# A change to a kernel

A Trainium2 kernel in raw Bass. Each change is traced through the code before it is run; then its result is given, and at the end why.

## The inputs

The reference program's inputs, by name, type and shape:

~~~text
x: float32 [10000, 512]
src: int32 [20000]
dst: int32 [20000]
L0_gnn_W1: float32 [512, 1024]
L0_gnn_att_src1: float32 [4, 256]
L0_gnn_att_dst1: float32 [4, 256]
L0_gnn_b1: float32 [1024]
L0_gnn_W2: float32 [1024, 1024]
L0_gnn_att_src2: float32 [4, 256]
L0_gnn_att_dst2: float32 [4, 256]
L0_gnn_b2: float32 [1024]
L0_gnn_fcW: float32 [1024, 512]
L0_gnn_fcb: float32 [512]
L0_ffn_gate_w: float32 [1, 512, 8]
L0_ffn_experts: float32 [8, 512, 512]
~~~

## The kernel

This version passes the check below. Parts that the changes do not touch are left out, as marked.

~~~python
from contextlib import ExitStack
import concourse.bass as bass
from concourse import mybir
F32 = mybir.dt.float32
F32R = mybir.dt.float32r
BF16 = mybir.dt.bfloat16
I32 = mybir.dt.int32
ALU = mybir.AluOpType
ACT = mybir.ActivationFunctionType
AX = mybir.AxisListType.X
P = 128
N = 10000
E = 20000
D = 512
HEADS, HID = 4, 256
H = HEADS * HID
KD, KH = D // P, H // P
NT = (N + P - 1) // P
LAST = N - (NT - 1) * P
# ... lines 20 to 25 left out
C0, C1 = 128, 32
SLOPE = 0.2
BIG = 1e30
EXPERTS = 8
# ... lines 30 to 41 left out
    def early(self, lag):
        return isinstance(self.n, int) and self.n < lag
def steps(eng, body, before, after=0, tiles=NT):
# ... lines 45 to 56 left out
def gnn_ffn_kernel(nc, x, src, dst, W1, att_src1, att_dst1, b1, W2, att_src2, att_dst2, b2, fcW, fcb,
                   gate_w, experts, out):
    ctx = ExitStack()
    with ctx:
        def sb(name, shape, dt=F32):
            return ctx.enter_context(nc.sbuf_tensor(name, shape, dt))
        def sem(name):
            return ctx.enter_context(nc.semaphore(name))
# ... lines 65 to 70 left out
        ps = [ctx.enter_context(nc.psum_tensor(f"ps{n}", [P, 1024], F32)) for n in range(4)]
        ident = sb("ident", [P, P])
        ones = sb("ones", [P, P])
        before = sb("before", [P, P])
        tile_base = sb("tile_base", [P, TT])
        node_id = sb("node_id", [P, TT])
        iota = sb("iota", [P, P])
# ... lines 78 to 85 stand in the diff
            return gat_weights.enter_context(nc.sbuf_tensor(name, shape, dt))
        wA_hi = sbw("wA_hi", [P, KD * H], F32R)
        wA_lo = sbw("wA_lo", [P, KD * H], F32R)
        wB_hi = sbw("wB_hi", [P, KH * H], F32R)
        wB_lo = sbw("wB_lo", [P, KH * H], F32R)
        early = ExitStack()
# ... lines 92 to 135 left out
        w_in = [sem("w_in0"), sem("w_in1")]
        w_hi_done = sem("w_hi_done")
        w_lo_done = sem("w_lo_done")
# ... lines 139 to 163 left out
        def sbg(name, shape, dt=F32):
            return gat.enter_context(nc.sbuf_tensor(name, shape, dt))
# ... lines 166 to 172 left out
        near_h = [sbg(f"near_h{c}", [P, 2, H]) for c in range(2)]
        diag = [sbg("diag0", [P, HEADS, C0]), sbg("diag1", [P, HEADS, C1])]
# ... lines 175 to 193 stand in the diff
        act_lo = sbg("act_lo", [P, H], F32R)
        result = sbg("result", [P, 2, H])
        bias_row = sbg("bias_row", [P, H])
        m_ix = sbg("m_ix", [P, 2], I32)
        m_row = sbg("m_row", [P, P, 2], I32)
# ... lines 199 to 208 left out
        x_h = sbg("x_h", [P, H])
        x_hot_t = sbg("x_hot_t", [P, P])
        x_hot = sbg("x_hot", [P, P])
# ... lines 212 to 218 stand in the diff
        xT = sbg("xT", [P, D])
# ... lines 220 to 228 stand in the diff
                def s(name):
                    return sem(f"{name}_{n}")
# ... lines 231 to 235 left out
                self.diag_ready = s("diag_ready")
                self.spread = s("spread")
# ... lines 238 to 243 stand in the diff
                self.denom_read = s("denom_read")
                self.gathered_ready = s("gathered_ready")
# ... lines 246 to 268 left out
        x_again_got = sem("x_again_got")
        x_plus_ready = sem("x_plus_ready")
        var_ready = sem("var_ready")
# ... lines 272 to 353 left out
        W_PIECES = [(W1, 0, p) for p in range(2)] + [(W2, 1, p) for p in range(4)]
        def w_view(w, piece):
            return w.rearrange("(k p) n -> p k n", p=P)[:, 2 * piece:2 * piece + 2, :]
        def more_chunks(eng, t, body):
            count = eng.value_load(table[0:1, 1, bass.ds(t.n, 1)], min_val=0, max_val=E // P + 1)
            with eng.If(count > 0):
                before_it = eng.value_load(table[0:1, 2, bass.ds(t.n, 1)], min_val=0, max_val=E // P + 1)
                with eng.Fori(0, count) as j:
                    body(before_it + j, j)
        @block.sync
        def _(sp):
# ... lines 365 to 368 left out
            for n, (w, layer, piece) in enumerate(W_PIECES):
                if n >= 2:
                    sp.wait_ge(w_hi_done, n - 1)
                    sp.wait_ge(w_lo_done, n - 1)
                sp.dma_start(stage[:, n % 2, :].rearrange("p (k n) -> p k n", k=2), w_view(w, piece)).then_inc(w_in[n % 2], 16)
                if piece == 0:
                    if layer == 1:
                        sp.wait_ge(w_lo_done, 2)
                    for m, a in enumerate(((att_src1, att_dst1), (att_src2, att_dst2))[layer]):
                        sp.dma_start(att_vec[:, m, :], a.rearrange("(o h) c -> o (h c)", o=1).to_broadcast((P, H))).then_inc(att_in[layer], 16)
            def store_h1(t):
# ... lines 380 to 383 left out
                sp.dma_start(h_rows[0][bass.ds(t.n * P, P), :], h_out[:, t.s, :]).then_inc(h1_stored[t.s], 16)
            def load_x(t):
# ... lines 386 to 389 left out
                rows = P if not (isinstance(t.n, int) and t.n == NT - 1) else LAST
                sp.dma_start(x_in[0:rows, t.s, :], x[bass.ds(t.n * P, rows), :]).then_inc(x_got[t.s], 16)
# ... lines 392 to 395 left out
            sp.dma_start(att_rows[0].rearrange("(t p) a -> p t a", p=P), att[0][:, 0:NT, :]).then_inc(att_stored, 16)
            for n in range(2):
                sp.wait_ge(h1_stored[n], 16 * ((NT + 1 - n) // 2))
            sp.wait_ge(att_stored, 16)
            sp.sem_inc(phase, 1)
# ... lines 401 to 413 stand in the diff
                    if t is None:
                        return
                    first = sp.value_load(table[0:1, 0, bass.ds(t.n, 1)], min_val=0, max_val=E)
                    if not t.early(2):
                        sp.wait_ge(L.max_ready, t.n - 1)
                    rows = packed[bass.ds(first, 2 * P), :]
                    sp.dma_start(ix[:, t.s, :, :], rows.rearrange("(c p) w -> p c w", p=P)).then_inc(L.listed[t.s], 16)
                    sp.dma_start(dst_row[:, t.s, :, :].rearrange("p e w -> p (e w)"),
                                 packed[bass.ds(first, C0 + C1), :].rearrange("(o e) w -> o (e w)", o=1).to_broadcast((P, 2 * (C0 + C1)))).then_inc(L.listed[t.s], 16)
                def own_rows(t):
                    if t is None:
                        return
                    if not t.early(2):
                        sp.wait_ge(L.gathered_ready, t.n - 1)
                    sp.dma_start(own[:, t.s, :], h_rows[n][bass.ds(t.n * P, P), :]).then_inc(L.own_got[t.s], 16)
                def x_rows(t):
# ... lines 430 to 440 stand in the diff
                    def body(v, j):
                        first = sp.value_load(table[0:1, 0, bass.ds(t.n, 1)], min_val=0, max_val=E)
                        start = nc.s_assert_within(first + j * P + (C0 + C1), 0, E + P, skip_runtime_bounds_check_because="a tile's chunks end at most a chunk past the last edge")
                        rows = packed[bass.ds(start, P), :]
                        sp.wait_ge(used, v + 1)
                        sp.dma_start(to[0][:], rows).then_inc(listed, 16)
                        sp.dma_start(to[1][:].rearrange("p e w -> p (e w)"),
                                     rows.rearrange("(o e) w -> o (e w)", o=1).to_broadcast((P, 2 * P))).then_inc(listed, 16)
                    more_chunks(sp, t, body)
                def store(t):
                    if t is None:
                        return
                    if n == 0:
                        sp.wait_ge(L.copied, 2 * (t.n + 1))
                        sp.dma_start(h_rows[1][bass.ds(t.n * P, P), :], result[:, t.s, :]).then_inc(L.stored[t.s], 16)
                    else:
                        sp.wait_ge(xn2_ready, t.n + 1)
                        rows = P if not (isinstance(t.n, int) and t.n == NT - 1) else LAST
# ... lines 459 to 468 stand in the diff
                for m in range(2):
                    sp.wait_ge(L.stored[m], 16 * (n + 1) * ((NT + 1 - m) // 2))
                if n == 0:
                    sp.wait_ge(L.extra_read, NT)
                    sp.dma_start(att_rows[1].rearrange("(t p) a -> p t a", p=P), att[1][:, 0:NT, :]).then_inc(att_stored, 16)
# ... lines 474 to 485 left out
        def _(pool):
# ... lines 487 to 510 left out
            def scatter(k, c, wait):
# ... lines 512 to 515 left out
                pool.tensor_copy(pos_col[:, slot, :], e_pos[:, bass.ds(2 * k + c, 1)]).then_inc(col_copied, 1)
                pool.tensor_copy(row_col[:, slot, :], e_row[:, bass.ds(2 * k + c, 1), :].rearrange("p o w -> p (o w)")).then_inc(col_copied, 1)
# ... lines 518 to 532 left out
            for m in range(2):
                pool.memset(near_h[m][:], 0.0)
            pool.memset(near_att[:], 0.0)
            pool.memset(hot_t[:], 0.0)
            pool.memset(m_att[:], 0.0)
# ... lines 538 to 544 stand in the diff
                def fetch(to, rows_of, index, got):
                    pool.indirect_dma_start(out=to, out_offset=None, in_=rows_of,
                                            in_offset=bass.IndirectOffsetOnAxis(ap=index, axis=0),
                                            bounds_check=nodes_end, oob_is_err=False).then_inc(got, 16)
                def spread_diag(to, terms, rows):
                    one = ident[0:rows, 0:to.shape[2]].rearrange("p (o e) -> p o e", o=1).to_broadcast((rows, HEADS, to.shape[2]))
                    return pool.tensor_tensor(to[0:rows, :, :], one, terms.rearrange("p (h o) -> p h o", o=1).to_broadcast((rows, HEADS, to.shape[2])), ALU.mult)
                def gathers(t):
                    if t is None:
                        return
                    if not t.early(2):
                        pool.wait_ge(L.msg_ready, t.n - 1)
                        pool.sem_inc(passed, 1)
                    pool.wait_ge(L.src_ready, t.n + 1)
                    pool.sem_inc(passed, 1)
                    fetch(near_att[:, t.s, 0, :], att_rows[n], src_ok[:, t.s, 0, :], L.att_got[t.s])
                    fetch(near_att[0:C1, t.s, 1, :], att_rows[n], src_ok[0:C1, t.s, 1, :], L.att_got[t.s])
                    fetch(near_h[0][:, t.s, :], h_rows[n], src_ok[:, t.s, 0, :], L.h_got[t.s])
                    fetch(near_h[1][0:C1, t.s, :], h_rows[n], src_ok[0:C1, t.s, 1, :], L.h_got[t.s])
                def diagonals(t):
                    if t is None:
                        return
                    pool.wait_ge(L.att_got[t.s], 32 * (t.h + 1))
                    if not t.early(1):
                        pool.wait_ge(L.spread, t.n)
                    pool.sem_inc(passed, 1)
                    spread_diag(diag[0], near_att[:, t.s, 0, 0:HEADS], C0)
                    spread_diag(diag[1], near_att[0:C1, t.s, 1, 0:HEADS], C1)
                    pool.sem_inc(passed, 1)
                    pool.engine_nop().then_inc(L.diag_ready, 1)
                def own_messages(t):
# ... lines 576 to 582 stand in the diff
                    pool.tensor_tensor(own_msg[:].rearrange("p (h c) -> p h c", h=HEADS), own[:, t.s, :].rearrange("p (h c) -> p h c", h=HEADS),
                                       weight_own[:, t.s, :].rearrange("p (h o) -> p h o", o=1).to_broadcast((P, HEADS, HID)), ALU.mult).then_inc(L.own_ready, 1)
                def m_body(v, j):
# ... lines 586 to 596 left out
                def plus(t):
# ... lines 598 to 609 stand in the diff
                    pool.wait_ge(var_ready, t.n + 1)
# ... lines 611 to 625 stand in the diff
            gat_layer(0, layers[0])
# ... lines 627 to 640 left out
            for e in range(EXPERTS):
                pool.wait_ge(ew_hi_done, e + 1)
                pool.tensor_tensor(ew_lo[:, e, :, :], ew_in[:, e % 2, :, :], ew_hi[:, e, :, :].bitcast(F32), ALU.subtract).then_inc(ew_lo_done, 1)
# ... lines 644 to 656 left out
            def add(t):
                if t is None:
                    return
                pool.wait_ge(y_ready, t.n + 1)
                pool.wait_ge(add_ready, t.n + 1)
                if not t.early(1):
                    pool.wait_ge(added, 16 * t.n)
                pool.sem_inc(passed, 1)
                pool.indirect_dma_start(out=out, out_offset=bass.IndirectOffsetOnAxis(ap=add_at[:, t.s, :], axis=0),
                                        in_=y_tok[:, t.s, :], in_offset=None, bounds_check=tokens_end, oob_is_err=True,
                                        compute_op=ALU.add).then_inc(added, 16)
# ... lines 668 to 672 left out
        def _(act):
            for n, (w, layer, piece) in enumerate(W_PIECES):
                act.wait_ge(w_in[n % 2], 16 * (n // 2 + 1))
                hi = (wA_hi, wB_hi)[layer]
                act.activation(hi[:, piece * 2048:(piece + 1) * 2048], stage[:, n % 2, :], ACT.Copy).then_inc(w_hi_done, 1)
# ... lines 678 to 683 left out
            def high(t):
# ... lines 685 to 689 left out
                act.activation(xT_hi[:, t.s, :], ps[1][:, t.s * 512:t.s * 512 + 512], ACT.Copy).then_inc(xhi_ready, 1)
            def left(t):
# ... lines 692 to 696 left out
                act.activation(h_out[:, t.s, 0:512], ps[2 * t.s][:, 0:512], ACT.Copy).then_inc(h1_left, 1)
# ... lines 698 to 701 left out
            steps(act, step, 2, 1)
# ... lines 703 to 710 stand in the diff
                        act.activation(to[0:rows, m * HID:(m + 1) * HID], h[0:rows, m * HID:(m + 1) * HID], ACT.Copy, scale=w[0:rows, m:m + 1])
# ... lines 712 to 724 left out
                def copy_out(t, half):
                    if t is None or n == 1:
                        return
                    act.wait_ge((L.first_done, L.second_done)[half], t.n + 1)
                    if half == 0 and not t.early(2):
                        act.wait_ge(L.stored[t.s], 16 * t.h)
                    act.activation(result[:, t.s, half * 512:half * 512 + 512], ps[0][:, half * 512:half * 512 + 512], ACT.Copy).then_inc(L.copied, 1)
                def messages(t):
                    if t is None:
                        return
                    act.wait_ge(L.e_ready, t.n + 1)
                    act.wait_ge(L.h_got[t.s], 32 * (t.h + 1))
                    if not t.early(1):
                        act.wait_ge(L.summed, t.n)
                    act.activation(weight_own[:, t.s, :], e_own[:, t.s, :], ACT.Exp)
                    for c in range(2):
# ... lines 741 to 749 stand in the diff
                    act.wait_ge(xn2_turned, t.n + 1)
                    if not t.early(1):
# ... lines 752 to 763 stand in the diff
                act.wait_ge(phase, 10 + 5 * n)
# ... lines 765 to 769 left out
            def split(e):
                act.wait_ge(ew_got[e % 2], 16 * (e // 2 + 1))
                act.activation(ew_hi[:, e, :, :], ew_in[:, e % 2, :, :], ACT.Copy).then_inc(ew_hi_done, 1)
# ... lines 773 to 787 left out
            def high(t):
# ... lines 789 to 793 left out
                act.activation(tT_hi[:, t.s, :], ps[1][:, t.s * 512:t.s * 512 + 512], ACT.Copy).then_inc(tok_hi, 1)
            def scale(t):
# ... lines 796 to 803 left out
                act.activation(y_tok[:, t.s, :], ps[2 * t.s][:, 0:512], ACT.Copy, scale=factor[:, bass.ds(t.n, 1), :].rearrange("p o w -> p (o w)")).then_inc(y_ready, 1)
# ... lines 805 to 809 left out
        def _(pe):
# ... lines 811 to 830 left out
            def products(t):
# ... lines 832 to 837 left out
                if t.early(1):
                    pe.wait_ge(w_lo_done, 2)
                    pe.wait_ge(w_hi_done, 2)
                o = ps[2 * t.s]
                for half in range(2):
                    for k in range(KD):
                        w = slice(k * H + half * 512, k * H + half * 512 + 512)
                        a = slice(k * P, (k + 1) * P)
                        cols = o[:, half * 512:half * 512 + 512]
# ... lines 847 to 849 left out
                cols = ps[3][:, 512:520]
# ... lines 851 to 865 left out
            pe.matmul(ps[3][:, 512:512 + TT], ones[:], other_count[:], start=True, stop=True).then_inc(parts_summed, 1)
# ... lines 867 to 874 stand in the diff
                pe.sem_inc(L.x_used, 1)
                def turn(t):
                    if t is None:
                        return
                    pe.wait_ge(L.gathered_ready, t.n + 1)
                    if not t.early(1):
                        pe.wait_ge(L.lo_ready, t.n)
# ... lines 882 to 916 stand in the diff
                    def m_body(v, j):
                        pe.wait_ge(L.m_diag_ready, v + 1)
                        pe.matmul(ps[3][:, 0:512], ones[:], m_diag[:].rearrange("p h e -> p (h e)"), start=True, stop=True).then_inc(L.m_spread, 1)
                    more_chunks(pe, t, m_body)
                def at_edges(t):
# ... lines 922 to 927 stand in the diff
                def product(t, part, after):
                    if t is None:
                        return
                    if part == 0:
                        pe.wait_ge(L.lo_ready, t.n + 1)
                        if not t.early(1):
                            pe.wait_ge(L.copied, 2 * t.n if n == 0 else t.n)
                    blocks = range(KH) if n == 0 else range(part * KH // 2, (part + 1) * KH // 2)
                    half = part if n == 0 else 0
                    cols = ps[0][:, half * 512:half * 512 + 512]
# ... lines 938 to 943 left out
                    if n == 0 and part == 1:
                        if after is not None:
                            pe.wait_ge(L.e_ready, after.n + 1)
                        else:
                            pe.wait_ge(L.denom_read, NT)
# ... lines 949 to 963 left out
                def gate_product(t, after):
# ... lines 965 to 967 left out
                    if after is not None:
                        pe.wait_ge(L.e_ready, after.n + 1)
                    else:
                        pe.wait_ge(L.denom_read, NT)
                    if not t.early(1):
                        pe.wait_ge(L.extra_read, t.n)
                    for k in range(KD):
                        mm = pe.matmul(ps[3][:, 544:552], xT[:, k * P:(k + 1) * P], gate_cols[:, k, :], start=(k == 0), stop=(k == KD - 1))
# ... lines 976 to 983 stand in the diff
                    gate_turn(s(-1))
# ... lines 985 to 1034 left out
            def product(t):
# ... lines 1036 to 1041 left out
                cols = ps[2 * t.s][:, 0:512]
# ... lines 1043 to 1054 left out
        def _(dve):
# ... lines 1056 to 1077 left out
            for n, (w, layer, piece) in enumerate(W_PIECES):
                hi, lo = ((wA_hi, wA_lo), (wB_hi, wB_lo))[layer]
                cols = slice(piece * 2048, (piece + 1) * 2048)
                dve.wait_ge(w_in[n % 2], 16 * (n // 2 + 1))
# ... lines 1082 to 1093 left out
                dve.wait_ge(w_hi_done, n + 1)
                dve.tensor_tensor(lo[:, cols], stage[:, n % 2, :], hi[:, cols].bitcast(F32), ALU.subtract)
                dve.drain().then_inc(w_lo_done, 1)
# ... lines 1097 to 1114 left out
            def normalise(t):
# ... lines 1116 to 1130 left out
                dve.tensor_scalar(x_norm[:, t.s, :], x_in[:, t.s, :], ln_mv[:, t.s, 0:1], ln_rstd[:, t.s, 0:1],
                                  ALU.subtract, ALU.mult).then_inc(xn_ready, 1)
            def low(t):
# ... lines 1134 to 1136 left out
                dve.tensor_tensor(xT_lo[:, t.s, :], ps[1][:, t.s * 512:t.s * 512 + 512], xT_hi[:, t.s, :].bitcast(F32),
                                  ALU.subtract).then_inc(xlo_ready, 1)
# ... lines 1139 to 1171 left out
            dve.tensor_tensor(table[:, 2, :], loops_scan[:], loops_f[:], ALU.subtract)
            dve.drain().then_inc(table_done, 1)
# ... lines 1174 to 1181 stand in the diff
                dve.sem_inc(L.m_used, 1)
                dve.wait_ge(bias_in, 16 * (n + 1))
                def low(t):
# ... lines 1185 to 1187 left out
                    dve.scalar_tensor_tensor(act_lo[:], ps[1][:], 0.0, act_hi[:].bitcast(F32), ALU.max, ALU.subtract).then_inc(L.lo_ready, 1)
                def leaky(to, a):
                    dve.scalar_tensor_tensor(to, a, SLOPE, a, ALU.mult, ALU.max)
                def sources(t):
                    if t is None:
                        return
                    dve.wait_ge(L.listed[t.s], 32 * (t.h + 1))
                    dve.tensor_scalar(at_tile[:, t.s, :], ix[:, t.s, :, :].bitcast(F32)[:, :, 1], tile_base[:, bass.ds(t.n, 1)], None, ALU.subtract)
                    dve.drain()
                    dve.tensor_scalar(off_tile[:, t.s, :], at_tile[:, t.s, :], float(P), float(NOWHERE), ALU.is_ge, ALU.mult)
# ... lines 1198 to 1203 stand in the diff
                    dve.tensor_scalar(hot[:, t.s, :], iota[:], at_tile[:, t.s, 0:1], None, ALU.is_equal)
                    dve.tensor_scalar(hot1[0:C1, t.s, :], iota[0:C1, :], at_tile[0:C1, t.s, 1:2], None, ALU.is_equal)
                    dve.tensor_scalar(hot_t[:, 0:C0 + C1], dst_row[:, t.s, :, :].bitcast(F32)[:, :, 1], node_id[:, bass.ds(t.n, 1)], None, ALU.is_equal)
                    dve.drain()
                    dve.tensor_scalar(miss[:], hot_t[:, 0:C0 + C1], 1.0, BIG, ALU.subtract, ALU.mult)
                    dve.drain()
                def highest(t):
                    if t is None:
                        return
                    dve.wait_ge(L.spread, t.n + 1)
# ... lines 1214 to 1220 stand in the diff
                    dve.tensor_tensor(top[:], top[:], mine[:, 0:HEADS], ALU.max)
                    dve.drain()
                    def m_body(v, j):
                        dve.wait_ge(L.m_listed, 32 * (v + 1))
                        dve.tensor_scalar(m_small[:, 0:1], m_ix[:].bitcast(F32)[:, 1:2], tile_base[:, bass.ds(t.n, 1)], None, ALU.subtract)
                        dve.tensor_scalar(m_miss[:], m_row[:].bitcast(F32)[:, :, 1], node_id[:, bass.ds(t.n, 1)], None, ALU.is_equal)
                        dve.drain()
                        dve.tensor_scalar(m_small[:, 1:2], m_small[:, 0:1], float(P), float(NOWHERE), ALU.is_ge, ALU.mult)
                        dve.tensor_scalar(m_miss[:], m_miss[:], 1.0, BIG, ALU.subtract, ALU.mult)
                        dve.drain()
                        dve.tensor_tensor(m_src[:], m_ix[:, 0:1], m_small[:, 1:2], ALU.add).then_inc(L.m_src_ready, 1)
                        dve.wait_ge(L.m_spread, v + 1)
                        dve.tensor_tensor(seen[:, :, 0:P], ps[3][:, 0:512].rearrange("p (h e) -> p h e", h=HEADS),
                                          m_miss[:].rearrange("p (o e) -> p o e", o=1).to_broadcast((P, HEADS, P)), ALU.add)
                        dve.drain()
                        dve.tensor_reduce(m_top[:], seen[:, :, 0:P], AX, ALU.max)
                        dve.drain()
                        dve.tensor_tensor(top[:], top[:], m_top[:], ALU.max)
                        dve.drain().then_inc(L.m_used, 1)
                    more_chunks(dve, t, m_body)
                    dve.tensor_tensor(e_own[:, t.s, :], mine[:, 0:HEADS], mine[:, HEADS:2 * HEADS], ALU.add)
                    dve.tensor_tensor(top[:], top[:], mine[:, HEADS:2 * HEADS], ALU.add)
                    dve.tensor_copy(maxima[:, HEADS:2 * HEADS], mine[:, HEADS:2 * HEADS])
                    dve.drain()
                    leaky(maxima[:, 0:HEADS], top[:])
                    leaky(e_own[:, t.s, :], e_own[:, t.s, :])
                    dve.drain()
                    dve.tensor_tensor(e_own[:, t.s, :], e_own[:, t.s, :], maxima[:, 0:HEADS], ALU.subtract)
                    dve.drain().then_inc(L.max_ready, 1)
                def exponents(t):
# ... lines 1251 to 1264 stand in the diff
                        dve.tensor_scalar(x_small[:, 0:1], x_ix[:].bitcast(F32)[:, 1:2], tile_base[:, bass.ds(t.n, 1)], None, ALU.subtract)
                        dve.tensor_scalar(x_hot_t[:], x_row[:].bitcast(F32)[:, :, 1], node_id[:, bass.ds(t.n, 1)], None, ALU.is_equal)
                        dve.drain()
                        dve.tensor_scalar(x_hot[:], iota[:], x_small[:, 0:1], None, ALU.is_equal)
# ... lines 1269 to 1273 left out
                        dve.wait_ge(L.x_at_edges, v + 1)
# ... lines 1275 to 1279 left out
                        dve.tensor_tensor(x_e[:], x_e[:], ps[3][:, 0:HEADS], ALU.subtract).then_inc(L.x_e_ready, 1)
                    return x_body
                def denominators(t):
                    if t is None:
                        return
                    dve.wait_ge(L.summed, t.n + 1)
                    dve.scalar_tensor_tensor(denom[:], ps[3][:, 512:512 + HEADS], 1e-16, weight_own[:, t.s, :], ALU.add, ALU.add).then_inc(L.denom_read, 1)
                def gather(t):
                    if t is None:
                        return
# ... lines 1290 to 1302 stand in the diff
                        return
                    dve.wait_ge(L.second_done, t.n + 1)
                    dve.tensor_copy(att[1][:, bass.ds(t.n, 1), :].rearrange("p o a -> p (o a)"), ps[3][:, 536:544]).then_inc(L.extra_read, 1)
                def gate_terms(t):
# ... lines 1307 to 1309 left out
                    dve.tensor_copy(gates[:, bass.ds(t.n, 1), :].rearrange("p o a -> p (o a)"), ps[3][:, 544:552]).then_inc(L.extra_read, 1)
                def residual(t):
# ... lines 1312 to 1314 left out
                    dve.wait_ge(x_plus_ready, t.n + 1)
# ... lines 1316 to 1318 left out
                    dve.tensor_tensor(result[:, t.s, 0:D], ps[0][:, 0:D], x_plus[:], ALU.add).then_inc(L.copied, 1)
                def moments(t):
                    if t is None or n == 0:
                        return
                    dve.drain()
                    dve.bn_stats(ln2[:, 0:6], result[:, t.s, 0:D])
                    dve.drain()
                    dve.bn_aggr(ln2[:, 6:8], ln2[:, 0:6])
                    dve.drain()
                    dve.tensor_scalar(ln2[:, 8:9], ln2[:, 7:8], EPS_LN, None, ALU.add).then_inc(var_ready, 1)
                def normalise2(t):
# ... lines 1330 to 1340 left out
                    dve.tensor_scalar(result[:, t.s, D:2 * D], result[:, t.s, 0:D], ln2[:, 6:7], ln2[:, 11:12], ALU.subtract, ALU.mult)
                    dve.drain().then_inc(xn2_ready, 1)
                def step(s):
# ... lines 1344 to 1360 stand in the diff
            gat_layer(0, layers[0])
            gat_layer(1, layers[1])
            dve.wait_ge(consts, 3)
            dve.tensor_scalar(work[:], gates[:], GATE_MIN, None, ALU.max)
# ... lines 1365 to 1375 left out
            for i in range(SINKHORN_ITERS):
# ... lines 1377 to 1384 left out
                dve.tensor_tensor(work[:], logp[:], by_expert(col_a[:]), ALU.subtract).then_inc(to_log, 1)
# ... lines 1386 to 1394 left out
                dve.tensor_tensor(work[:], logp[:], by_token(row_a[:]), ALU.subtract).then_inc(to_log, 1)
# ... lines 1396 to 1500 left out
            def fetch_index(t):
# ... lines 1502 to 1505 left out
                dve.tensor_copy(fetch_at[:, t.s, :], token[:, bass.ds(t.n, 1), :].rearrange("p o w -> p (o w)")).then_inc(fetch_ready, 1)
            def add_index(t):
# ... lines 1508 to 1511 left out
                dve.tensor_copy(add_at[:, t.s, :], token[:, bass.ds(t.n, 1), :].rearrange("p o w -> p (o w)")).then_inc(add_ready, 1)
            def low(t):
# ... lines 1514 to 1516 left out
                dve.tensor_tensor(tT_lo[:, t.s, :], ps[1][:, t.s * 512:t.s * 512 + 512], tT_hi[:, t.s, :].bitcast(F32), ALU.subtract).then_inc(tok_lo, 1)
# ... lines 1518 to 1543 left out
~~~

## The check

Each version is built for the chip and then run in the instruction-level simulator with its race detector on. The run must end, and the outputs must be finite and agree with the reference within bounds. A version can fail by a data race, a semaphore race, a deadlock, NaN or inf, wrong values, a read of memory that it has not written, or a refusal by the build. The simulator fills memory that was never written with NaN and refuses most reads of bytes that still belong to an earlier tile.

## Change 1, to the kernel above

~~~diff
--- before.py
+++ after.py
@@ -78,8 +78,8 @@
         wa_hi = [sb(f"wa{n}_hi", [P, k, 2 * HEADS], F32R) for n, k in ((1, KD), (2, KH))]
         wa_lo = [sb(f"wa{n}_lo", [P, k, 2 * HEADS], F32R) for n, k in ((1, KD), (2, KH))]
         att = [sb(f"att{n}", [P, TT, 2 * HEADS]) for n in (1, 2)]
+        gates = att[0][:, 0:NT, :]
         self_count = sb("self_count", [P, TT])
-        gates = sb("gates", [P, NT, EXPERTS])
         table = sb("table", [1, 3, TT], I32)
         gat_weights = ExitStack()
         def sbw(name, shape, dt=F32):
@@ -175,19 +175,20 @@
         hot_t = sbg("hot_t", [P, 2 * P])
         miss = sbg("miss", [P, C0 + C1])
         seen = sbg("seen", [P, HEADS, C0 + C1])
-        hot = sbg("hot", [P, 2, P])
-        hot1 = sbg("hot1", [P, 2, P])
+        hot = sbg("hot", [P, 2, P], F32R)
+        hot1 = sbg("hot1", [P, 2, P], F32R)
         top = sbg("top", [P, HEADS])
         m_top = sbg("m_top", [P, HEADS])
+        x_maxima = sbg("x_maxima", [P, 2 * HEADS])
         maxima = sbg("maxima", [P, 2 * HEADS])
         e_in = sbg("e_in", [P, 2, HEADS])
         e_own = sbg("e_own", [P, 2, HEADS])
         weight = sbg("weight", [P, 2, HEADS])
         weight_own = sbg("weight_own", [P, 2, HEADS])
-        message = [sbg(f"message{c}", [P, H]) for c in range(2)]
+        msg_hi = [sbg(f"msg{c}_hi", [P, H], F32R) for c in range(2)]
+        msg_lo = [sbg(f"msg{c}_lo", [P, H], F32R) for c in range(2)]
         own = sbg("own", [P, 2, H])
         own_msg = sbg("own_msg", [P, H])
-        total = sbg("total", [P, H])
         denom = sbg("denom", [P, HEADS])
         gathered = sbg("gathered", [P, H])
         act_hi = sbg("act_hi", [P, H], F32R)
@@ -212,7 +213,6 @@
         x_e = sbg("x_e", [P, HEADS])
         x_weight = sbg("x_weight", [P, HEADS])
         x_msg = sbg("x_msg", [P, H])
-        x_again = sbg("x_again", [P, D])
         fcb_row = sbg("fcb_row", [P, D])
         x_plus = sbg("x_plus", [P, D])
         ln2 = sbg("ln2", [P, 16])
@@ -220,9 +220,6 @@
         gate_cols = sbg("gate_cols", [P, KD, EXPERTS])
         half_neg = sbg("half_neg", [P, 1])
         phase = sem("phase")
-        fc_in = [sem("fc_in0"), sem("fc_in1")]
-        fc_hi = sem("fc_hi")
-        fc_lo = sem("fc_lo")
         small_in = sem("small_in")
         class Layer:
             def __init__(self, n):
@@ -238,6 +235,8 @@
                 self.max_ready = s("max_ready")
                 self.at_edges = s("at_edges")
                 self.e_ready = s("e_ready")
+                self.seen_read = s("seen_read")
+                self.weighed = s("weighed")
                 self.msg_ready = s("msg_ready")
                 self.own_ready = s("own_ready")
                 self.summed = s("summed")
@@ -401,13 +400,13 @@
             sp.wait_ge(phase, 5)
             for n in range(4):
                 if n >= 2:
-                    sp.wait_ge(fc_hi, n - 1)
-                    sp.wait_ge(fc_lo, n - 1)
+                    sp.wait_ge(w_hi_done, len(W_PIECES) + n - 1)
+                    sp.wait_ge(w_lo_done, len(W_PIECES) + n - 1)
                 sp.dma_start(own[:, n % 2, :].rearrange("p (k n) -> p k n", k=2),
-                             fcW.rearrange("(k p) n -> p k n", p=P)[:, 2 * n:2 * n + 2, :]).then_inc(fc_in[n % 2], 16)
+                             fcW.rearrange("(k p) n -> p k n", p=P)[:, 2 * n:2 * n + 2, :]).then_inc(w_in[n % 2], 16)
             sp.dma_start(fcb_row[:], fcb.rearrange("(o n) -> o n", o=1).to_broadcast((P, D))).then_inc(small_in, 16)
             sp.dma_start(gate_cols[:], gate_w[0].rearrange("(k p) e -> p k e", p=P)).then_inc(small_in, 16)
-            sp.wait_ge(fc_lo, 4)
+            sp.wait_ge(w_lo_done, len(W_PIECES) + 4)
             def gat_layer(n, L):
                 sp.dma_start(bias_row[:], (b1, b2)[n].rearrange("(o n) -> o n", o=1).to_broadcast((P, H))).then_inc(bias_in, 16)
                 def lists(t):
@@ -430,11 +429,11 @@
                     if t is None or n == 0:
                         return
                     if not t.early(1):
-                        sp.wait_ge(x_plus_ready, t.n)
-                    elif t.early(1):
+                        sp.wait_ge(L.copied, t.n)
+                    else:
                         sp.wait_ge(consts, 2)
                     rows = P if not (isinstance(t.n, int) and t.n == NT - 1) else LAST
-                    sp.dma_start(x_again[0:rows, :], x[bass.ds(t.n * P, rows), :]).then_inc(x_again_got, 16)
+                    sp.dma_start(x_plus[0:rows, :], x[bass.ds(t.n * P, rows), :]).then_inc(x_again_got, 16)
                 def more_lists(t, to, listed, used):
                     if t is None:
                         return
@@ -459,10 +458,10 @@
                         sp.dma_start(out[bass.ds(t.n * P, rows), :], result[0:rows, t.s, 0:D]).then_inc(L.stored[t.s], 16)
                         sp.dma_start(xn_rows[bass.ds(t.n * P, rows), :], result[0:rows, t.s, D:2 * D]).then_inc(L.stored[t.s], 16)
                 def step(s):
+                    more_lists(s(2), (m_ix, m_row), L.m_listed, L.m_used)
                     more_lists(s(1), (x_ix, x_row), L.x_listed, L.x_used)
-                    more_lists(s(2), (m_ix, m_row), L.m_listed, L.m_used)
+                    x_rows(s(0))
                     own_rows(s(2))
-                    x_rows(s(1))
                     store(s(-1))
                     lists(s(4))
                 steps(sp, step, 4, 1)
@@ -538,7 +537,7 @@
             pool.memset(x_att[:], 0.0)
             pool.memset(x_h[:], 0.0)
             pool.memset(half_neg[:], -0.5)
-            pool.memset(x_again[:], 0.0)
+            pool.memset(x_plus[:], 0.0)
             pool.drain().then_inc(consts, 1)
             nodes_end = pool.to_reg(NPAD - 1)
             def gat_layer(n, L):
@@ -576,7 +575,7 @@
                     if t is None:
                         return
                     pool.wait_ge(L.own_got[t.s], 16 * (t.h + 1))
-                    pool.wait_ge(L.msg_ready, t.n + 1)
+                    pool.wait_ge(L.weighed, 2 * t.n + 1)
                     if not t.early(1):
                         pool.wait_ge(L.gathered_ready, t.n)
                     pool.sem_inc(passed, 1)
@@ -598,12 +597,10 @@
                     if t is None or n == 0:
                         return
                     pool.wait_ge(x_again_got, 16 * (t.n + 1))
-                    if not t.early(1):
-                        pool.wait_ge(var_ready, t.n)
-                    else:
+                    if t.early(1):
                         pool.wait_ge(small_in, 32)
                     pool.sem_inc(passed, 1)
-                    pool.tensor_tensor(x_plus[:], x_again[:], fcb_row[:], ALU.add).then_inc(x_plus_ready, 1)
+                    pool.tensor_tensor(x_plus[:], x_plus[:], fcb_row[:], ALU.add).then_inc(x_plus_ready, 1)
                 def power(t):
                     if t is None or n == 0:
                         return
@@ -611,15 +608,15 @@
                     pool.sem_inc(passed, 1)
                     pool.tensor_tensor(ln2[:, 9:10], ln2[:, 8:9], half_neg[:], ALU.pow).then_inc(pow_ready, 1)
                 def step(s):
+                    own_messages(s(1))
+                    power(s(-1))
+                    if s(2) is not None:
+                        more_chunks(pool, s(2), m_body)
                     if s(1) is not None:
                         more_chunks(pool, s(1), x_body)
-                    diagonals(s(2))
-                    if s(2) is not None:
-                        more_chunks(pool, s(2), m_body)
-                    power(s(-1))
-                    own_messages(s(1))
+                    gathers(s(3))
                     plus(s(0))
-                    gathers(s(3))
+                    diagonals(s(3))
                 steps(pool, step, 3, 1)
                 pool.drain().then_inc(phase, 1)
                 pool.wait_ge(phase, 10 + 5 * n)
@@ -703,8 +700,8 @@
             act.drain().then_inc(phase, 1)
             act.wait_ge(phase, 5)
             for n in range(4):
-                act.wait_ge(fc_in[n % 2], 16 * (n // 2 + 1))
-                act.activation(wA_hi[:, n * 1024:(n + 1) * 1024], own[:, n % 2, :], ACT.Copy).then_inc(fc_hi, 1)
+                act.wait_ge(w_in[n % 2], 16 * (len(W_PIECES) // 2 + n // 2 + 1))
+                act.activation(wA_hi[:, n * 1024:(n + 1) * 1024], own[:, n % 2, :], ACT.Copy).then_inc(w_hi_done, 1)
             def gat_layer(n, L):
                 def by_head(to, rows, h, w):
                     for m in range(HEADS):
@@ -741,9 +738,10 @@
                         act.activation(weight[:, c, :], e_in[:, c, :], ACT.Exp, bias=drop[:, t.s, c:c + 1])
                     act.drain()
                     act.activation(weight_own[:, t.s, :], weight_own[:, t.s, :], ACT.Copy, scale=self_count[:, bass.ds(t.n, 1)])
-                    by_head(message[0], C0, near_h[0][:, t.s, :], weight[:, 0, :])
-                    by_head(message[1], C1, near_h[1][:, t.s, :], weight[:, 1, :])
-                    act.drain().then_inc(L.msg_ready, 1)
+                    by_head(msg_hi[0], C0, near_h[0][:, t.s, :], weight[:, 0, :])
+                    act.drain().then_inc(L.weighed, 1)
+                    by_head(msg_hi[1], C1, near_h[1][:, t.s, :], weight[:, 1, :])
+                    act.drain().then_inc(L.weighed, 1)
                 def gate_input(t):
                     if t is None or n == 0:
                         return
@@ -752,12 +750,12 @@
                         act.wait_ge(gates_done, t.n)
                     act.activation(xT[:], ps[0][:, 512:1024], ACT.Copy).then_inc(xT_ready, 1)
                 def step(s):
+                    copy_out(s(-1), 1)
+                    gate_input(s(-2))
                     high(s(0))
                     if s(1) is not None:
                         more_chunks(act, s(1), x_body)
-                    copy_out(s(-1), 1)
                     copy_out(s(0), 0)
-                    gate_input(s(-2))
                     messages(s(2))
                 steps(act, step, 2, 2)
                 act.drain().then_inc(phase, 1)
@@ -867,8 +865,8 @@
             pe.drain().then_inc(phase, 1)
             pe.wait_ge(phase, 5)
             pe.wait_ge(consts, 2)
-            pe.wait_ge(fc_hi, 4)
-            pe.wait_ge(fc_lo, 4)
+            pe.wait_ge(w_hi_done, len(W_PIECES) + 4)
+            pe.wait_ge(w_lo_done, len(W_PIECES) + 4)
             def gat_layer(n, L):
                 w_hi, w_lo = ((wB_hi, wB_lo), (wA_hi, wA_lo))[n]
                 width = (H, D)[n]
@@ -882,35 +880,40 @@
                     for k in range(KH):
                         mm = pe.transpose(ps[1][:, k * P:(k + 1) * P], gathered[:, k * P:(k + 1) * P], ident[:])
                     mm.then_inc(L.turned, 1)
-                def add(rows, one_hot, msg, w, start, stop):
-                    for half in range(2):
-                        pe.matmul(ps[2][:, half * 512:half * 512 + 512], one_hot, msg[0:rows, half * 512:half * 512 + 512], start=start, stop=stop)
-                    return pe.matmul(ps[3][:, 512:512 + HEADS], one_hot, w, start=start, stop=stop)
-                def sums(t):
+                def sums(t, after):
                     if t is None:
                         return
                     pe.wait_ge(L.msg_ready, t.n + 1)
-                    if not t.early(1):
-                        pe.wait_ge(L.gathered_ready, t.n)
-                    if not t.early(2):
-                        if n == 0:
-                            pe.wait_ge(L.extra_read, t.n - 1)
-                        elif not t.early(4):
-                            pe.wait_ge(L.extra_read, t.n - 3)
-                    add(C0, hot[:, t.s, :], message[0], weight[:, 0, :], True, False)
+                    def add(parts, one_hot, msgs, start, stop):
+                        for half in range(2):
+                            for i, msg in enumerate(msgs):
+                                pe.matmul(ps[2][:, half * 512:half * 512 + 512], one_hot, msg[0:parts, half * 512:half * 512 + 512],
+                                          start=start and i == 0, stop=stop and i == len(msgs) - 1)
+                    add(C0, hot[:, t.s, :], (msg_hi[0], msg_lo[0]), True, False)
+                    if after is not None:
+                        pe.wait_ge(L.seen_read, after.n + 1)
+                    else:
+                        pe.wait_ge(L.extra_read, NT - (2, 4)[n])
+                    by_node = ps[3][:, 512:512 + HEADS]
+                    pe.matmul(by_node, hot[:, t.s, :].bitcast(F32), weight[:, 0, :], start=True, stop=False)
                     def x_body(v, j):
                         pe.wait_ge(L.x_src_ready, v + 1)
-                        pe.matmul(ps[3][:, 0:2 * HEADS], x_hot_t[:], maxima[:], start=True, stop=True).then_inc(L.x_at_edges, 1)
+                        pe.matmul(ps[3][:, 0:2 * HEADS], x_hot_t[:], x_maxima[:], start=True, stop=True).then_inc(L.x_at_edges, 1)
                         pe.wait_ge(L.x_msg_ready, v + 1)
-                        add(P, x_hot[:], x_msg, x_weight[:], False, False).then_inc(L.x_used, 1)
+                        add(P, x_hot[:], (x_msg,), False, False)
+                        pe.matmul(by_node, x_hot[:], x_weight[:], start=False, stop=False).then_inc(L.x_used, 1)
                     more_chunks(pe, t, x_body)
-                    add(C1, hot1[0:C1, t.s, :], message[1], weight[0:C1, 1, :], False, True).then_inc(L.summed, 1)
-                def spread(t, before_t):
+                    add(C1, hot1[0:C1, t.s, :], (msg_hi[1], msg_lo[1]), False, True)
+                    pe.matmul(by_node, hot1[0:C1, t.s, :].bitcast(F32), weight[0:C1, 1, :], start=False, stop=True).then_inc(L.summed, 1)
+                def spread(t):
                     if t is None:
                         return
                     pe.wait_ge(L.diag_ready, t.n + 1)
                     if not t.early(1):
-                        pe.wait_ge(L.denom_read, t.n)
+                        pe.wait_ge(L.e_ready, t.n)
+                    lag = (3, 5)[n]
+                    if not t.early(lag):
+                        pe.wait_ge(L.extra_read, t.n - lag + 1)
                     pe.matmul(ps[3][:, 0:512], ones[:], diag[0][:].rearrange("p h e -> p (h e)"), start=True, stop=True)
                     pe.matmul(ps[3][:, 640:640 + HEADS * C1], ones[0:C1, :], diag[1][0:C1, :, :].rearrange("p h e -> p (h e)"),
                               start=True, stop=True).then_inc(L.spread, 1)
@@ -922,6 +925,8 @@
                     if t is None:
                         return
                     pe.wait_ge(L.max_ready, t.n + 1)
+                    if not t.early(1):
+                        pe.wait_ge(L.denom_read, t.n)
                     for c in range(2):
                         mm = pe.matmul(ps[3][:, 520 + 8 * c:528 + 8 * c], hot_t[:, c * P:(c + 1) * P], maxima[:], start=True, stop=True)
                     mm.then_inc(L.at_edges, 1)
@@ -976,8 +981,8 @@
                     mm.then_inc(gates_done, 1)
                 def step(s):
                     turn(s(0))
-                    sums(s(1))
-                    spread(s(2), s(1))
+                    spread(s(2))
+                    sums(s(1), s(2))
                     product(s(0), 0, None)
                     at_edges(s(2))
                     product(s(0), 1, s(2))
@@ -1174,8 +1179,8 @@
             dve.drain().then_inc(phase, 1)
             dve.wait_ge(phase, 5)
             for n in range(4):
-                dve.wait_ge(fc_hi, n + 1)
-                dve.tensor_tensor(wA_lo[:, n * 1024:(n + 1) * 1024], own[:, n % 2, :], wA_hi[:, n * 1024:(n + 1) * 1024].bitcast(F32), ALU.subtract).then_inc(fc_lo, 1)
+                dve.wait_ge(w_hi_done, len(W_PIECES) + n + 1)
+                dve.tensor_tensor(wA_lo[:, n * 1024:(n + 1) * 1024], own[:, n % 2, :], wA_hi[:, n * 1024:(n + 1) * 1024].bitcast(F32), ALU.subtract).then_inc(w_lo_done, 1)
             dve.wait_ge(small_in, 32)
             dve.wait_ge(consts, 2)
             def gat_layer(n, L):
@@ -1198,6 +1203,10 @@
                     dve.tensor_scalar(drop[:, t.s, :], at_tile[:, t.s, :], float(P), -BIG, ALU.is_ge, ALU.mult)
                     dve.drain()
                     dve.tensor_tensor(src_ok[:, t.s, :, :].rearrange("p c o -> p (c o)"), ix[:, t.s, :, 0], off_tile[:, t.s, :], ALU.add).then_inc(L.src_ready, 1)
+                def keep_maxima(t):
+                    if t is None:
+                        return
+                    dve.tensor_copy(x_maxima[:], maxima[:])
                 def masks(t):
                     if t is None:
                         return
@@ -1214,7 +1223,7 @@
                     for a, b, bank in ((0, C0, ps[3][:, 0:512]), (C0, C0 + C1, ps[3][:, 640:640 + HEADS * C1])):
                         dve.tensor_tensor(seen[:, :, a:b], bank.rearrange("p (h e) -> p h e", h=HEADS),
                                           miss[:, a:b].rearrange("p (o e) -> p o e", o=1).to_broadcast((P, HEADS, b - a)), ALU.add)
-                    dve.drain()
+                    dve.drain().then_inc(L.seen_read, 1)
                     dve.tensor_reduce(top[:], seen[:], AX, ALU.max)
                     dve.drain()
                     mine = att[n][:, bass.ds(t.n, 1), :].rearrange("p o a -> p (o a)")
@@ -1251,14 +1260,22 @@
                     if t is None:
                         return
                     dve.wait_ge(L.at_edges, t.n + 1)
-                    if not t.early(1):
-                        dve.wait_ge(L.msg_ready, t.n)
                     at = ps[3][:, 520:536].rearrange("p (c a) -> p c a", c=2)
                     dve.tensor_tensor(e_in[:], near_att[:, t.s, :, 0:HEADS], at[:, :, HEADS:2 * HEADS], ALU.add)
                     dve.drain()
                     leaky(e_in[:], e_in[:])
                     dve.drain()
                     dve.tensor_tensor(e_in[:], e_in[:], at[:, :, 0:HEADS], ALU.subtract).then_inc(L.e_ready, 1)
+                def low_messages(t):
+                    if t is None:
+                        return
+                    for c, rows in ((0, C0), (1, C1)):
+                        dve.wait_ge(L.weighed, 2 * t.n + 1 + c)
+                        for m in range(HEADS):
+                            cols = slice(m * HID, (m + 1) * HID)
+                            dve.scalar_tensor_tensor(msg_lo[c][0:rows, cols], near_h[c][0:rows, t.s, cols], weight[0:rows, c, m:m + 1],
+                                                     msg_hi[c][0:rows, cols].bitcast(F32), ALU.mult, ALU.subtract)
+                    dve.drain().then_inc(L.msg_ready, 1)
                 def x_body_of(t):
                     def x_body(v, j):
                         dve.wait_ge(L.x_listed, 32 * (v + 1))
@@ -1290,13 +1307,13 @@
                     dve.drain()
                     dve.wait_ge(L.own_ready, t.n + 1)
                     dve.reciprocal(denom[:], denom[:])
-                    dve.tensor_tensor(total[:], ps[2][:], own_msg[:], ALU.add)
+                    dve.tensor_tensor(own_msg[:], ps[2][:], own_msg[:], ALU.add)
                     dve.drain()
                     if not t.early(1):
                         dve.wait_ge(L.turned, t.n)
                     for m in range(HEADS):
                         c = slice(m * HID, (m + 1) * HID)
-                        dve.scalar_tensor_tensor(gathered[:, c], total[:, c], denom[:, m:m + 1], bias_row[:, c], ALU.mult, ALU.add)
+                        dve.scalar_tensor_tensor(gathered[:, c], own_msg[:, c], denom[:, m:m + 1], bias_row[:, c], ALU.mult, ALU.add)
                     dve.drain().then_inc(L.gathered_ready, 1)
                 def terms(t):
                     if t is None or n == 1:
@@ -1344,17 +1361,19 @@
                     terms(s(-1))
                     gate_terms(s(-3))
                     residual(s(-1))
+                    keep_maxima(s(1))
+                    sources(s(3))
+                    masks(s(2))
+                    moments(s(-1))
                     low(s(0))
+                    highest(s(2))
                     if s(1) is not None:
                         more_chunks(dve, s(1), x_body_of(s(1)))
                     denominators(s(1))
-                    masks(s(2))
-                    highest(s(2))
-                    moments(s(-1))
                     gather(s(1))
+                    exponents(s(2))
                     normalise2(s(-1))
-                    exponents(s(2))
-                    sources(s(3))
+                    low_messages(s(2))
                 steps(dve, step, 3, 3)
                 dve.drain().then_inc(phase, 1)
                 dve.wait_ge(phase, 10 + 5 * n)
~~~

### Trace

1. The hunks, in order.
 - `gates` becomes the view `att[0][:, 0:NT, :]` and its own tile goes.
 - `hot` and `hot1` become F32R. `x_maxima` is new, `message` becomes `msg_hi` and `msg_lo`, and `total` and `x_again` go.
 - `fc_in`, `fc_hi` and `fc_lo` go. `seen_read` and `weighed` are new per layer.
 - SP: fc loads use `w_in`, `w_hi_done`, `w_lo_done`. `x_rows` writes `x_plus` at s(0), gated by `L.copied`. `more_lists` serves m before x.
 - Pool: memset of `x_plus`, `own_messages` on `weighed`, `plus` in place, new step order with `diagonals(s(3))`.
 - ACT: fc counts, `msg_hi` with two `weighed` increments, new step order.
 - PE: fc counts, `sums` with hi/lo terms and a late `by_node`, `spread` before `sums` with new waits, `at_edges` waits `denom_read`.
 - DVE: fc counts, `keep_maxima`, `seen_read`, `low_messages`, `own_msg` updated in place, new step order.

2. `gates` over `att[0]`. Both have 8 columns (EXPERTS 8, 2*HEADS 8), and NT is 79. Could layer 1 still need `att[0]`? The `mine` read uses `att[n]`, so `att[1]` there. The DMA that reads `att[0]` is followed by `sp.wait_ge(att_stored, 16)` and `sp.sem_inc(phase, 1)`, before the GAT layers. `gate_terms` writes all 79 tiles before `work` reads them. This closes.

3. Space and semaphores. Per partition, `msg_lo` adds 8192 bytes and `x_maxima` 32. `total` frees 4096, `x_again` 2048 and `gates` 2528, so the total falls by 448 bytes. Three names (four semaphores) go and four come.

4. fc counts. `W_PIECES` has 6 entries, so each `w_in` ends at 48 and both done counters at 6. For n=0 ACT waits 16*(3+0+1)=64; for n=3 it waits 80. SP at n=2 waits for 7 on both counters, so piece 0 has been read by ACT and DVE before its `own` slot is reloaded. PE waits for 10. Each slot has one load in flight, so no other increment can fill the count.

5. `x_plus` as load target. With s(0)=k, SP waits `L.copied` ≥ k, which is `residual(k-1)`, early in DVE step k. `residual(k-1)` waits for `x_plus_ready` k, from Pool step k-1. So load k follows the last reader of k-1, and `plus(k)` follows `x_again_got` 16*(k+1). Tile 0 waits `consts` 2, behind the memset and its drain. On tile 78 rows past LAST keep finite old data and are not stored. The dropped `var_ready` wait is covered by the same chain.

6. `x_maxima`. In step k `keep_maxima(s(1))` copies the maxima of tile k+1, made by `highest` in step k-1, before `highest(s(2))` overwrites them. PE reads it after `x_src_ready`, which follows the drains in `highest`. The previous reader, `sums(k)`, ended before `denominators(k)` passed `summed`. This closes.

7. Can `sums(t)` overwrite `ps[2]` before `gather(t-1)` reads it, the `gathered_ready` wait being gone? `msg_ready` now comes from DVE `low_messages(t)`. In that DVE step `gather(s(1))`, tile t-1, stands before `low_messages(s(2))`, tile t, and a drain carries the increment. `pe.wait_ge(L.msg_ready, t.n + 1)` closes it.

8. Bank 7 holds `ps[3]` columns 512 up: by_node, edges, terms, gates and the second spread. In PE step k `spread(k+2)` waits `e_ready` ≥ k+2, so `exponents(k+1)` and the earlier `denominators(k)` are done. Layer 0 waits `extra_read` ≥ k, which is `terms(k-1)`. Layer 1 waits k-2, which is `gate_terms(k-3)`. Both precede `highest` in DVE step k. Then `by_node` waits `seen_read` k+3, after the spread columns are read and drained. For the last tile, k=77, the waits are 77 (`terms(76)`) and 75 (`gate_terms(74)`), matching `NT - (2, 4)[n]`. `at_edges(k+2)` waits `denom_read` k+2, which is `denominators(k+1)`.

9. Does another start=True cut the `by_node` group? The Trainium skill's PSUM page says `first_mm` clears the written bits of the whole bank in the quadrants. Between start and stop PE issues only the x bodies, whose starting matmul is in bank 6 (columns 0 to 7). `spread` is before and `at_edges` after. In `ps[2]` only the first hi term of each half starts, so lo adds. No group is cut.

10. Bank 6. DVE reads the spread, then the m chunks, then the x chunks. PE's m matmul needs `m_diag_ready`; how Pool reaches it is left out. PE's x matmul waits `x_src_ready`, issued after `highest` and its drains. The next spread waits `e_ready`, after the last `x_e` read.

11. Message buffers. ACT `messages(t)` waits `summed` ≥ t before writing `weight` and `msg_hi`, so PE is done with tile t-1. Its `e_ready` wait places it after `low_messages(t-1)`. DVE waits `weighed` 2t+1, then 2t+2, each from an ACT drain, before reading each hi part. `gathers(t+2)` waits `msg_ready` t+1, so `near_h` is no longer read. The removed `msg_ready` wait in `exponents` is covered by DVE having passed both `weighed` waits. Pool's 2t+1 follows the scaled `weight_own`; its slot is reused only after a later `own_ready` has passed through `gather`.

12. `sources(k+3)` now precedes `exponents(k+2)`. It writes the slots of k+1. ACT's use of `drop` and the fetches' use of `src_ok` for k+1 ended before its `weighed`, waited in step k-1. `masks(k+2)` takes the other slot. `hot` of that slot was last read by `sums(k)`, and `hot_t` by `at_edges(k+1)`; both were waited for in step k-1.

13. Deadlock, middle step k. DVE `sources(k+3)` needs SP `lists` from step k-1, gated by `highest(k+1)`. `low(k)` needs PE `turn(k)` and ACT `high(k)`, both ahead of x work. `highest(k+2)` needs `spread(k+2)`, whose diagonals Pool made in step k-1. The m chunks precede the x chunks on SP, Pool, PE and DVE alike. `gather(k+1)` needs `own_messages`, first on Pool. `low_messages(k+2)` needs ACT, after `copy_out(k,0)`, which needs `product(k,0)` behind `sums`. Pool `diagonals(k+3)` waits `spread` k+3, from PE in the same step. No cycle appears.

14. Operands and values. `hot.bitcast(F32)` keeps exact ones and zeros for the fp32 weight sum. The hi and lo terms are written as F32R, as `act_hi` and `act_lo` are. `low_messages` has only SBUF operands, all starting at partition 0. `own_msg` in place reads one PSUM tensor, within the skill's limit. The hi plus lo pair restores the fp32 product up to rounding.

15. Weighing. No fault was met on any traced path. The riskiest access is the `ps[2]` start in `sums` without `gathered_ready`, closed by `pe.wait_ge(L.msg_ready, t.n + 1)` and the order `gather` before `low_messages` on DVE. What remains uncertain is the hidden chunk bodies and the step helper. The forecast is that the version passes.

Verdict before the run: it passes the check (chance of passing: 85 in 100).

### Result

The version passed the check.

## Why change 1 passed

A near version failed with a data race:

~~~text
PsumBankConflict: PSUM bank conflict (core 0): DVE READ(ps3) and the earlier PE WRITE(ps3) both use PSUM bank 7, partitions 0-31, and nothing orders them: the earlier instruction is PE instruction #10591 and engine DVE is only synchronized with PE instructions through #10578.
Prior Instruction I-10320 :  PE Matmult out=[dt.float32@ps3_set+512:[[1024, 128], [1, 4]]] in=[dt.float32@weight_set:[[8, 128], [1, 4]], dt.float32@hot_set:[[256, 128], [1, 128]]] start_tensor_calc=True stop_tensor_calc=False tile_size=(128, 128) tile_position=(0, 0) 
[cut]
~~~

From that version to this one:

~~~diff
--- before.py
+++ after.py
@@ -893,4 +893,6 @@
                     if after is not None:
                         pe.wait_ge(L.seen_read, after.n + 1)
+                    else:
+                        pe.wait_ge(L.extra_read, NT - (2, 4)[n])
                     by_node = ps[3][:, 512:512 + HEADS]
                     pe.matmul(by_node, hot[:, t.s, :].bitcast(F32), weight[:, 0, :], start=True, stop=False)
~~~

The easiest break is the last tile's `by_node` start in PSUM bank 7, which also holds the `terms` and `gate_terms` columns. In the last `sums` (tile 78, step 77), `after` is None, so no `seen_read` wait exists. `msg_ready` 79 comes from `low_messages(78)` in DVE step 76, but DVE reads bank 7 again in step 77: `terms(76)` in layer 0 (columns 536 to 543) and `gate_terms(74)` in layer 1 (544 to 551). The line that holds is `pe.wait_ge(L.extra_read, NT - (2, 4)[n])`: 77 is met by `terms(76)` and 75 by `gate_terms(74)`.

The near version lacks exactly this `else`. Its message shows the `by_node` write (`weight_set`, `hot_set`, `start_tensor_calc=True`) against a DVE read of bank 7 that nothing orders. The DVE reader is likely one of those two; the message names neither it nor the layer.

In earlier steps the wait for `seen_read` k+3, which tile k+2 gives, covers this, because `highest` follows `terms` and `gate_terms` in the DVE step. Disjoint columns do not help: the message checks bank and partitions, and the Trainium skill's PSUM page gives the same rule, that two engines on one bank and quadrant at once collide.

On a chip. No chip run of this version is shown, and a pass in the simulator leaves that open.

The trace in hindsight. The forecast was right. Step 8 decided it: it gives the last-tile waits as 77 (`terms(76)`) and 75 (`gate_terms(74)`) and matches them to `NT - (2, 4)[n]`, the wait whose absence raised the race. Step 15 ranks the `ps[2]` start as riskiest, though the near failure lay in bank 7. The recounts agree: 448 bytes saved, four semaphores out and four in, fc waits 64 and 80. No step's conclusion is false, but step 9 is inexact in saying that PE issues only the x bodies between the start and stop of `by_node`: the `hot1` terms into `ps[2]` are issued there too, with `start` False, so they cut no group. Step 10 left Pool's m body open, and step 15 left the chunk bodies and `steps` open; the pass settles them only as far as this input runs them, and in the simulator only.

To carry over. When a PSUM start is ordered by a semaphore of a later tile, check the last tile, where that tile is None, and count which reads of other columns in the same bank remain unordered.
